# A change to a kernel

A Trainium2 kernel in raw Bass. Each change is traced through the code before it is run; then its result is given, and at the end why.

## The inputs

From the reference program:

~~~python
kernel_name = 'mk_seq_preln_d1_jaxref_r4_ec02d0'
~~~

The reference program's inputs, by name, type and shape:

~~~text
L0_attn_x: float32 [8, 1024, 256]
L0_attn_w_qkv: float32 [768, 256]
L0_attn_w_out: float32 [256, 256]
L0_attn_b_out: float32 [256]
L0_ffn_norm1_w: float32 [256]
L0_ffn_norm2_w: float32 [256]
L0_ffn_Wq: float32 [256, 256]
L0_ffn_Wdkv: float32 [128, 256]
L0_ffn_Wuk: float32 [256, 128]
L0_ffn_Wuv: float32 [256, 128]
L0_ffn_Wo: float32 [256, 256]
L0_ffn_ln_g: float32 [128]
L0_ffn_ln_b: float32 [128]
L0_ffn_gate_w: float32 [4, 256]
L0_ffn_gate_b: float32 [4]
L0_ffn_W1: float32 [4, 1024, 256]
L0_ffn_b1: float32 [4, 1024]
L0_ffn_W2: float32 [4, 256, 1024]
L0_ffn_b2: float32 [4, 256]
~~~

## The kernel

This version passes the check below. Parts that the changes do not touch are left out, as marked.

~~~python
from contextlib import ExitStack
import concourse.bass as bass
from concourse import mybir
P = 128
D = 256
HEADS, HD = 16, 16
LAT = 128
EXPERTS, HID = 4, 1024
B, T = 8, 1024
TT = T // P
DC = D // P
HC = HID // P
HALF = 512
GROUP = 4
GROUPS = HEADS // GROUP
VC = P // GROUP
PARTS = 3
TERMS = [(0, 0), (1, 0), (2, 0), (0, 1), (1, 1), (0, 2)]
STACK = len(TERMS) * HD
SCALE = 1.0 / 4.0
MASKED = -1e30
SLOTS = 3
UNROLL = 17
TILES = -(-(B * TT + EXPERTS - 1) // UNROLL) * UNROLL
GATHERED = 4
F32 = mybir.dt.float32
I32 = mybir.dt.int32
U32 = mybir.dt.uint32
BF16 = mybir.dt.bfloat16
ALU = mybir.AluOpType
ACT = mybir.ActivationFunctionType
AX_X = mybir.AxisListType.X
ROOT_GUESS = 0x5F3759DF
STEPS = []
for _h in range(2):
    for _kb in range(4 * _h + 4):
        _lo = max(_kb * P, _h * HALF)
        STEPS.append((_h, _kb, _lo, (_h + 1) * HALF - _lo))
NSTEP = len(STEPS)
NALL = GROUPS * NSTEP
UNITS = [("q", 0), ("k", 0), ("q", 1), ("k", 1)]
BEHIND = {0: [0, 1, 2, 3], 1: [0, 2, 1, 3]}
def closes(s):
    i = s % NSTEP
    return i == NSTEP - 1 or STEPS[i + 1][0] != STEPS[i][0]
def project_first(q):
    items = [(0, ("getx", q)), (0, ("table", 0, q)), (9, ("stat", 0, 0, q)), (10, ("stat", 0, 1, q)), (10, ("root", 0, q)),
             (11, ("norm", 0, 0, q)), (12, ("norm", 0, 1, q)), (13, ("turn", "xt0", 0, q)),
             (14, ("turn", "xt0", 1, q))]
    for n, u in enumerate(BEHIND[0]):
        at = (20, 24, 32, 36)[n]
        items += [(at, ("proj", 0, u, q)), (at + 1, ("split", 0, u, 0, 0, q)), (at + 1, ("swap", 0, u, q)),
                  (at + 1, ("sine", 0, u, q)), (at + 2, ("split", 0, u, 0, 1, q)), (at + 2, ("cosine", 0, u, q)),
                  (at + 2, ("split", 0, u, 1, 0, q)), (at + 3, ("parts", 0, u, 0, q)), (at + 3, ("split", 0, u, 1, 1, q)),
                  (at + 4, ("parts", 0, u, 1, q))]
    items += [(41, ("v", 0, 0, q)), (43, ("v", 0, 1, q))]
    return sorted(items, key=lambda x: x[0])
def project_second(q):
    items = [(0, ("turn", "yt0", 0, q)), (0, ("turn", "yt0", 1, q)), (1, ("table", 1, q)),
             (13, ("residual", q)), (15, ("op", 0, 0, q)), (15, ("op", 0, 1, q)),
             (16, ("stat", 1, 0, q)), (17, ("stat", 1, 1, q)), (18, ("root", 1, q)),
             (19, ("root", 4, q)), (20, ("norm", 1, 0, q)), (21, ("norm", 1, 1, q)),
             (22, ("turn", "xt1", 0, q)), (22, ("turn", "xt1", 1, q)), (23, ("lat", q)), (24, ("stat", 3, 0, q)),
             (24, ("stat", 3, 1, q)), (25, ("root", 3, q)), (26, ("norm", 3, 1, q)),
             (27, ("turn", "lt", 0, q)), (33, ("v", 1, 0, q)), (34, ("v", 1, 1, q))]
    for at, u in ((23, 0), (26, 2), (28, 1), (31, 3)):
        items += [(at, ("proj", 1, u, q)), (at + 1, ("swap", 1, u, q)), (at + 1, ("sine", 1, u, q)),
                  (at + 2, ("cosine", 1, u, q)), (at + 2, ("split", 1, u, 1, 0, q)), (at + 3, ("split", 1, u, 1, 1, q)),
                  (at + 4, ("parts", 1, u, 1, q))]
    return sorted(items, key=lambda x: x[0])
def finish(q):
    return [(1, ("turn", "yt1", 0, q)), (1, ("turn", "yt1", 1, q)), (2, ("op", 1, 0, q)), (2, ("op", 1, 1, q)),
            (3, ("stat", 2, 0, q)), (3, ("stat", 2, 1, q)), (4, ("root", 2, q)),
            (5, ("norm", 2, 0, q)), (6, ("norm", 2, 1, q)), (6, ("sum", q)), (7, ("turn", "xt2", 0, q)),
            (7, ("turn", "xt2", 1, q)), (8, ("gate", q)), (9, ("pick", q)), (10, ("oht", q)), (11, ("b2", 0, q)),
            (11, ("b2", 1, q)), (12, ("rows", q))]
LARGE = ()
def spread(own, others):
    items, done = [], 0
    for n, item in enumerate(own):
        upto = (n + 1) * len(others) // len(own)
        now = others[done:upto]
        if now and now[0][0] in LARGE:
            items.append(("begin", now[0]))
        items += [item] + now
        done = upto
    return items
def attention(a, q, beside):
    items = []
    beside = list(beside)
    for s in range(NALL):
        g, i = divmod(s, NSTEP)
        half = STEPS[i][0]
        own = [("num", a, s, pair, q) for pair in range(2)]
        if a == 0:
            per = 16 // (4 * half + 4)
            at = per * (i - 4 * half)
            own += [("den", a, g, n % GROUP, 4 * half + n // GROUP, q) for n in range(at, at + per)]
        if s >= 1:
            own.append(("pv", a, s - 1, q))
        if s >= 2 and closes(s - 2):
            own.append(("ot", a, (s - 2) // NSTEP, STEPS[(s - 2) % NSTEP][0], q))
        now = []
        while beside and beside[0][0] <= s:
            now.append(beside.pop(0)[1])
        items += spread(own, now)
    items += [("pv", a, NALL - 1, q), ("ot", a, GROUPS - 1, 1, q)]
    return items + [x for _, x in beside]
def maxima(g, q, at):
    return ([(at + n // 5, ("max", 1, g, n // TT, n % TT, q)) for n in range(GROUP * TT)]
            + [(at + 7, ("mx", 1, g, q)), (at + 7, ("maxrow", g, q))])
def merged(*lists):
    return sorted((x for items in lists for x in items), key=lambda x: x[0])
def second_attention(q, others):
    beside = [(0, ("group", 1, 1, q)), (NSTEP, ("group", 1, 2, q)), (2 * NSTEP, ("group", 1, 3, q))]
    for g in range(1, GROUPS):
        beside += maxima(g, q, NSTEP * (g - 1) + 2)
    return attention(1, q, merged(beside, others))
def items_of_start():
    alone = lambda part: [x for _, x in part]
    return (alone(project_first(0)) + [("group", 0, 0, 0)]
            + attention(0, 0, [(0, ("group", 0, 1, 0)), (NSTEP, ("group", 0, 2, 0)), (2 * NSTEP, ("group", 0, 3, 0))])
            + alone(project_first(1)) + [("group", 0, 0, 1)])
def items_of_loop():
    groups = [(0, ("group", 0, 1, 1)), (NSTEP, ("group", 0, 2, 1)), (2 * NSTEP, ("group", 0, 3, 1)),
              (3 * NSTEP, ("group", 1, 0, 0))]
    return (attention(0, 1, merged(finish(-1), project_second(0), groups, maxima(0, 0, 3 * NSTEP + 3)))
            + second_attention(0, merged(project_first(2), [(3 * NSTEP, ("group", 0, 0, 2))])))
def items_of_end():
    alone = lambda part: [x for _, x in part]
    return (alone(merged(finish(-1), project_second(0))) + [("group", 1, 0, 0)] + alone(maxima(0, 0, 0))
            + second_attention(0, []) + alone(finish(0)))
class Plan:
    USE_SLOT = ("turn", "proj", "swap", "v", "num", "den", "max", "op", "lat", "gate", "oht", "b2")
    def __init__(self, items):
        self.items = items
        self.first_of = {}
        def number(test):
            return {x: n for n, x in enumerate(x for x in items if test(x))}
        self.begun = {x[1] for x in items if x[0] == "begin"}
        uses = [x[1] if x[0] == "begin" else x for x in items if x not in self.begun]
        self.slot = {x: n for n, x in enumerate(x for x in uses if x[0] in self.USE_SLOT)}
        self.bank = number(lambda x: x[0] in ("ot", "mx"))
        self.pv = number(lambda x: x[0] == "pv")
        self.half = number(lambda x: x[0] == "pv" and closes(x[2]))
        self.unit = number(lambda x: x[0] == "proj")
        self.swap = number(lambda x: x[0] == "swap")
        self.cosine = number(lambda x: x[0] == "cosine")
        self.job = number(lambda x: x[0] == "split" and x[4] == 1)
        self.root = number(lambda x: x[0] == "root")
        self.normed = number(lambda x: x[0] == "norm" and x[2] == 1)
        self.pick = number(lambda x: x[0] == "pick")
        self.mx = number(lambda x: x[0] == "mx")
        self.getx = number(lambda x: x[0] == "getx")
        self.residual = number(lambda x: x[0] == "residual")
        self.table = number(lambda x: x[0] == "table")
        self.rows = number(lambda x: x[0] == "rows")
        self.at = {x: n for n, x in enumerate(items)}
        self.stacked, self.maxed, count, mcount = {}, {}, [0, 0], [0, 0]
        for x in items:
            if x[0] == "group":
                count[x[2] % 2] += 18 if x[1] == 0 else 9
                self.stacked[x[1:]] = count[x[2] % 2]
            if x[0] == "maxrow":
                mcount[x[1] % 2] += 1
                self.maxed[x[1:]] = mcount[x[1] % 2]
        self.stack_total, self.max_total = count, mcount
    def job_of(self, a, u, rotated, q):
        return self.job.get(("split", a, u, rotated, 1, q))
    def last_before(self, kind_test, item):
        n = self.at[item]
        found = [x for x in self.items[:n] if kind_test(x)]
        return found[-1] if found else None
def build(nc, x, wqkv, wout, bout, norms, wq, wdkv, wuk, wuv, wo, lnp, gate, gate_b, w1, b1, w2, b2,
          cos, sin, perm, ident_f, ident_b, mask_b, before, starts, tile_ids, token_ids, no_token, zero_row, zeros, out):
    rows = nc.dram_tensor("rows", ((B + 1) * T + 1, 2 * D), F32, kind="Internal").ap()
    chosen = nc.dram_tensor("chosen", (B + 1, P, TT, EXPERTS), F32, kind="Internal").ap()
    build_sequences(nc, x, wqkv, wout, bout, norms, wq, wdkv, wuk, wuv, wo, lnp, gate, gate_b, b2,
                    cos, sin, perm, ident_f, ident_b, mask_b, zeros, rows, chosen)
    build_experts(nc, rows, chosen, norms, w1, b1, w2, ident_f, before, starts, tile_ids, token_ids, no_token,
                  zero_row, out)
def build_sequences(nc, x, wqkv, wout, bout, norms, wq, wdkv, wuk, wuv, wo, lnp, gate, gate_b, b2,
                    cos, sin, perm, ident_f, ident_b, mask_b, zeros, rows, chosen):
    scratch = nc.dram_tensor("head_parts", (6, HEADS, PARTS, HD, T), BF16, kind="Internal").ap()
    max_scratch = nc.dram_tensor("max_parts", (2, PARTS, GROUP, T), BF16, kind="Internal").ap()
    with ExitStack() as ctx:
        def sb(name, shape, dt=F32):
            return ctx.enter_context(nc.sbuf_tensor(name, shape, dt))
        def sem(name):
            return ctx.enter_context(nc.semaphore(name))
        slots = [ctx.enter_context(nc.psum_tensor(f"slot{i}", [P, 2 * HALF], F32)) for i in range(SLOTS)]
        o_bank = ctx.enter_context(nc.psum_tensor("o_bank", [P, HALF], F32))
        t_bank = ctx.enter_context(nc.psum_tensor("t_bank", [P, HALF], F32))
        wqkv_sb = sb("wqkv_sb", [P, DC, 3 * D])
        wout_sb = sb("wout_sb", [P, DC, D])
        wq_sb = sb("wq_sb", [P, DC, D])
        wdkv_sb = sb("wdkv_sb", [P, DC, LAT])
        wuk_sb = sb("wuk_sb", [P, D])
        wuv_sb = sb("wuv_sb", [P, D])
        wo_sb = sb("wo_sb", [P, DC, D])
        gate_sb = sb("gate_sb", [P, DC, EXPERTS])
        bout_sb = sb("bout_sb", [P, D])
        gate_b_sb = sb("gate_b_sb", [P, EXPERTS])
        norms_sb = sb("norms_sb", [P, 2, DC])
        ln_sb = sb("ln_sb", [P, 2])
        b2_sb = sb("b2_sb", [EXPERTS, D])
        perm_sb = sb("perm_sb", [P, 2, P])
        idf = sb("idf", [P, P])
        idb = sb("idb", [P, P], BF16)
        mask_sb = sb("mask_sb", [P, 2, P], BF16)
        table_sb = sb("table_sb", [P, 2, T])
        xs = sb("xs", [P, TT, D])
        y0 = sb("y0", [P, TT, D])
        xn = sb("xn", [P, TT, D])
        zs = sb("zs", [P, TT, D])
        xt = sb("xt", [P, DC, T])
        tmp = sb("tmp", [P, 4 * T])
        qs = [tmp[:, 0:T], tmp[:, T:2 * T]]
        y0t = tmp[:, 0:DC * T].rearrange("p (c n) -> p c n", c=DC)
        cosq = tmp[:, 2 * T:3 * T]
        rot = tmp[:, 3 * T:4 * T]
        rest = sb("rest", [P, T])
        parts = sb("parts", [P, 2, PARTS, T], BF16)
        vs = [sb(f"vs{a}", [P, TT, HEADS, HD + 1]) for a in range(2)]
        plain = sb("plain", [P, 2, 2, GROUP * T], BF16)
        turned = sb("turned", [P, 2, 2, GROUP * T], BF16)
        xin = plain[:, 0, 0, :].bitcast(F32).rearrange("p (t d) -> p t d", t=TT)
        prob = sb("prob", [P, 2, GROUP * HALF])
        o_sb = sb("o_sb", [P, 2, HALF])
        sums = sb("sums", [P, TT, HEADS])
        recip = sb("recip", [P, 16])
        stats = sb("stats", [P, TT, 6])
        mv = sb("mv", [P, TT, 2])
        t8 = sb("t8", [P, 6, TT])
        xn_flat = xn[:].rearrange("p t d -> p (t d)")
        latn, latt = xn_flat[:, 0:T], xn_flat[:, T:2 * T]
        maxes = sb("maxes", [P, GROUP * TT])
        mrow = sb("mrow", [GROUP * TT, 2, P])
        mpart = sb("mpart", [GROUP * TT, PARTS, P], BF16)
        logits = sb("logits", [P, TT, EXPERTS])
        top = sb("top", [P, TT])
        onehot = sb("onehot", [P, TT, EXPERTS])
        oht = rest[0:EXPERTS, :]
        s_const = sem("s_const")
        values_padded = sem("values_padded")
        ones_written = sem("ones_written")
        slot_filled = [sem(f"slot_filled{i}") for i in range(SLOTS)]
        slot_drained = [sem(f"slot_drained{i}") for i in range(SLOTS)]
        v_step = sem("v_step")
        x_landed = sem("x_landed")
        residual_landed = sem("residual_landed")
        table_landed = sem("table_landed")
        normed = sem("normed")
        bias_added = sem("bias_added")
        cos_done = sem("cos_done")
        rot_done = sem("rot_done")
        split_done = sem("split_done")
        onehot_ready = sem("onehot_ready")
        parts_out = [sem(f"parts_out{i}") for i in range(2)]
        stack_in = [sem(f"stack_in{i}") for i in range(2)]
        pv_done = sem("pv_done")
        o_drained = sem("o_drained")
        t_filled = sem("t_filled")
        t_drained = sem("t_drained")
        max_split = sem("max_split")
        max_out = sem("max_out")
        max_in = [sem(f"max_in{i}") for i in range(2)]
        rows_out = sem("rows_out")
        in_loop = ([v_step, x_landed, residual_landed, table_landed, normed, bias_added,
                    cos_done, rot_done, split_done, onehot_ready, pv_done, o_drained, t_filled, t_drained,
                    max_split, max_out, rows_out] + slot_filled + slot_drained + parts_out + stack_in + max_in)
        consts = [(wqkv_sb, wqkv), (wout_sb, wout), (wq_sb, wq), (wdkv_sb, wdkv), (wuk_sb, wuk), (wuv_sb, wuv),
                  (wo_sb, wo), (gate_sb, gate), (bout_sb, bout), (gate_b_sb, gate_b), (norms_sb, norms),
                  (ln_sb, lnp), (b2_sb, b2), (perm_sb, perm), (idf, ident_f), (idb, ident_b), (mask_sb, mask_b),
                  (xs, zeros), (xn, zeros), (zs, zeros)]
        with nc.Block(no_gpsimd_drain=True) as block:
            @block.sync
            def _(sp):
                for dst, src in consts:
                    sp.dma_start(dst[:], src).then_inc(s_const, 16)
                sp.wait_ge(s_const, 16 * len(consts))
            @block.vector
            def _(dve):
                for a in range(2):
                    nc.vector.memset(vs[a][:, :, :, HD:HD + 1], 1.0).then_inc(values_padded, 1)
                nc.vector.memset(o_bank[:], 0.0).then_inc(values_padded, 1)
                dve.wait_ge(values_padded, 3)
            @block.gpsimd
            def _(pool):
                for par in range(2):
                    nc.gpsimd.memset(turned[STACK:STACK + PARTS, par, 1, :], 1.0).then_inc(ones_written, 1)
                pool.wait_ge(ones_written, 2)
        def run(items, b):
            plan = Plan(items)
            def filled(eng, key):
                n = plan.slot[key]
                eng.wait_ge(slot_filled[n % SLOTS], n // SLOTS + 1)
                return slots[n % SLOTS]
            def wait_drained(eng, key):
                n = plan.slot[key]
                eng.wait_ge(slot_drained[n % SLOTS], n // SLOTS + 1)
            def drained(key):
                return slot_drained[plan.slot[key] % SLOTS]
            def wait_normed(eng, which, q):
                eng.wait_ge(normed, plan.normed[("norm", which, 1, q)] + 1)
            def x_of(q):
                return x[bass.ds(b + q, 1)].rearrange("b (t p) d -> p (b t) d", p=P)
            def unit_before(n):
                return next(k for k, m in plan.unit.items() if m == n - 2)
            with nc.Block(no_gpsimd_drain=True) as block:
                @block.sync
                def _(sp):
                    def load_stack(dst, row, g, side, par):
                        h0 = GROUP * g
                        at = 0
                        for term in ([[0, 1, 2], [0, 1], [0]] if side == 0 else [[0], [0], [0], [1], [1], [2]]):
                            n = len(term) * HD
                            src = scratch[row, h0:h0 + GROUP, term[0]:term[-1] + 1].rearrange("h t d n -> (t d) h n")
                            sp.dma_start(dst[at:at + n, :].rearrange("p (h n) -> p h n", h=GROUP),
                                         src).then_inc(stack_in[par], 16)
                            at += n
                    out_count = [0, 0]
                    for item in items:
# ... lines 324 to 349 left out
                        elif kind == "group":
                            a, g = item[1:3]
                            par = g % 2
                            prior = plan.last_before(lambda k: k[0] == "pv" and k[2] // NSTEP % 2 == par
                                                     and k[2] % NSTEP == NSTEP - 2, item)
                            if prior:
                                sp.wait_ge(pv_done, plan.pv[prior] + 1)
# ... lines 357 to 367 left out
                        elif kind == "maxrow":
# ... lines 369 to 375 left out
                            sp.wait_ge(max_out, 16 * PARTS * (n + 1))
                            sp.dma_start(turned[STACK:STACK + PARTS, par, 0, :].rearrange("p (h n) -> p h n", h=GROUP),
                                         max_scratch[par]).then_inc(max_in[par], 16)
                        elif kind == "rows":
# ... lines 380 to 405 left out
                def _(pe):
                    def take(key):
                        n = plan.slot[key]
                        if n >= SLOTS:
                            pe.wait_ge(slot_drained[n % SLOTS], n // SLOTS)
                        return slots[n % SLOTS]
                    def give(key, ins):
                        ins.then_inc(slot_filled[plan.slot[key] % SLOTS], 1)
                    def part_of(key, part, n):
                        if key not in plan.begun:
                            return range(n)
                        return range(n // 2) if part == 0 else range(n // 2, n)
                    def turn(key, part):
                        what, c, q = key[1:]
# ... lines 420 to 424 left out
                        elif what == "lt":
                            wait_normed(pe, 3, q)
                            src = lambda t: latn[:, t * P:(t + 1) * P]
                        else:
                            if what == "xt1":
                                wait_normed(pe, 1, q)
                            elif what == "xt2":
                                wait_normed(pe, 2, q)
                            else:
                                last_ot = plan.last_before(lambda k: k[0] == "ot" and k[1] == 1, key)
                                if last_ot:
# ... lines 436 to 442 left out
                    def project(key, part):
                        a, u, q = key[1:]
                        tensor, blk = UNITS[u]
                        if a == 1 and tensor == "k":
                            wait_drained(pe, ("turn", "lt", 0, q))
                        else:
                            for c in range(DC):
                                wait_drained(pe, ("turn", f"xt{a}", c, q))
                        slot = take(key)
                        for half in part_of(key, part, 2):
# ... lines 453 to 455 left out
                            elif a == 1:
                                pairs = [(wq_sb[:, c, blk * P:(blk + 1) * P], xt[:, c, cols]) for c in range(DC)]
                            else:
                                at = (tensor == "k") * D + blk * P
                                pairs = [(wqkv_sb[:, c, at:at + P], xt[:, c, cols]) for c in range(DC)]
                            for c, (w, r) in enumerate(pairs):
                                last = nc.tensor.matmul(slot[:, cols], w, r, start=c == 0, stop=c == len(pairs) - 1)
                        if part:
                            give(key, last)
                    def swap(key):
                        a, u, q = key[1:]
                        wait_drained(pe, ("proj", a, u, q))
                        slot = take(key)
                        for half in range(2):
                            cols = slice(half * HALF, (half + 1) * HALF)
                            last = nc.tensor.matmul(slot[:, cols], perm_sb[:, a, :], qs[plan.swap[key] % 2][:, cols],
                                                    start=True, stop=True)
                        give(key, last)
                    def token_rows(key, part, l, w, width):
                        slot = take(key)
                        per = 2 * HALF // width
                        first = per * key[-2] if isinstance(key[-2], int) else 0
                        for i in part_of(key, part, per):
                            n = len(w)
                            for c in range(n):
                                last = nc.tensor.matmul(slot[:, i * width:(i + 1) * width], l(c, first + i), w[c],
                                                        start=c == 0, stop=c == n - 1)
                        if part:
                            give(key, last)
                    def channels(c, t):
                        return xt[:, c, t * P:(t + 1) * P]
                    def head(buf, par, side, j, rows_):
                        return buf[0:rows_, par, side, j * T:(j + 1) * T]
                    for item in items:
# ... lines 490 to 499 left out
                        elif kind == "v":
                            if item[1] == 0:
                                token_rows(item, part, channels, [wqkv_sb[:, c, 2 * D:3 * D] for c in range(DC)], D)
                            else:
                                wait_drained(pe, ("turn", "lt", 0, q))
                                token_rows(item, part, lambda c, t: latt[:, t * P:(t + 1) * P], [wuv_sb[:]], D)
                        elif kind == "op":
# ... lines 507 to 509 left out
                            if a == 0:
                                token_rows(item, part, lambda c, t: y0t[:, c, t * P:(t + 1) * P],
                                           [wout_sb[:, c, :] for c in range(DC)], D)
                            else:
                                token_rows(item, part, channels, [wo_sb[:, c, :] for c in range(DC)], D)
                        elif kind == "lat":
# ... lines 516 to 533 left out
                        elif kind == "b2":
                            wait_drained(pe, ("oht", q))
                            token_rows(item, part, lambda c, t: oht[:, t * P:(t + 1) * P], [b2_sb[:]], D)
                        elif kind == "num":
                            a, s, pair = item[1:4]
                            g, i = divmod(s, NSTEP)
                            half, kb, lo, w = STEPS[i]
                            diagonal = lo == kb * P
                            rows_ = STACK + PARTS * a
                            if i == 0 and pair == 0:
                                if a == 0 and (a, g, q) in plan.stacked:
                                    pe.wait_ge(stack_in[g % 2], 16 * plan.stacked[(a, g, q)])
# ... lines 546 to 552 left out
                            for k in range(2):
                                j = 2 * pair + k
                                dst = slot[:, k * HALF:k * HALF + w]
                                last = nc.tensor.matmul(
# ... lines 557 to 561 left out
                            give(item, last)
                        elif kind == "den":
                            g, j, qb = item[2:5]
                            slot = take(item)
# ... lines 566 to 570 left out
                        elif kind == "max":
# ... lines 572 to 576 left out
                            lhs = head(turned, g % 2, 0, j, STACK)[:, qb * P:(qb + 1) * P]
                            for at in range(0, w, HALF):
                                end = min(at + HALF, w)
                                nc.tensor.matmul(slot[:, at:end], lhs, head(turned, g % 2, 1, j, STACK)[:, at:end],
                                                 start=True, stop=end < w)
                            last = nc.tensor.matmul(slot[:, w - P:w], idb[:], mask_sb[:, 1, :], start=False, stop=True)
                            give(item, last)
                        elif kind == "pv":
                            a, s = item[1:3]
                            g, i = divmod(s, NSTEP)
                            half, kb, lo, w = STEPS[i]
                            for pair in range(2):
                                wait_drained(pe, ("num", a, s, pair, q))
                            n = sum(m < plan.pv[item] for m in (plan.pv[k] for k in plan.half))
                            if kb == 0 and n >= 1:
                                pe.wait_ge(o_drained, n)
                            for j in range(GROUP):
                                last = nc.tensor.matmul(
                                    o_bank[32 * j:32 * j + HD + 1, lo - half * HALF:HALF],
                                    vs[a][:, kb, GROUP * g + j, :],
                                    prob[:, plan.pv[item] % 2, j * HALF:j * HALF + w],
                                    start=kb == 0, stop=closes(s), tile_position=(0, 32 * j))
                            last.then_inc(pv_done, 1)
                        elif kind == "ot":
                            a, g, half = item[1:4]
                            n = plan.half[("pv", a, NSTEP * g + (3 if half == 0 else NSTEP - 1), q)]
                            pe.wait_ge(o_drained, n + 1)
                            if plan.bank[item] >= 1:
# ... lines 605 to 609 left out
                        elif kind == "mx":
                            wait_drained(pe, ("max", 1, item[2], GROUP - 1, TT - 1, q))
                            if plan.bank[item] >= 1:
                                pe.wait_ge(t_drained, plan.bank[item])
                            nc.tensor.transpose(t_bank[0:GROUP * TT, 0:P], maxes[:, :], idf[:]).then_inc(t_filled, 1)
                @block.scalar
                def _(act):
                    for item in items:
# ... lines 618 to 631 left out
                        elif kind == "v" and item[1] == 0:
                            h = item[2]
                            slot = filled(act, item)
                            nc.scalar.activation(vs[0][:, 4 * h:4 * h + 4, :, 0:HD],
                                                 slot[:].rearrange("p (t h d) -> p t h d", t=4, h=HEADS),
                                                 ACT.Copy).then_inc(drained(item), 1)
                        elif kind == "num":
                            s, pair = item[2:4]
                            w = STEPS[s % NSTEP][3]
                            n = plan.pv[("pv", item[1], s, q)]
                            if pair == 0 and n >= 2:
                                act.wait_ge(pv_done, n - 1)
                            slot = filled(act, item)
                            dst = prob[:, n % 2, 2 * pair * HALF:(2 * pair + 2) * HALF]
                            nc.scalar.activation(dst.rearrange("p (h n) -> p h n", h=2)[:, :, 0:w],
                                                 slot[:].rearrange("p (h n) -> p h n", h=2)[:, :, 0:w],
                                                 ACT.Exp, scale=SCALE).then_inc(drained(item), 1)
                        elif kind == "den":
                            g, j, qb = item[2:5]
                            slot = filled(act, item)
                            h = GROUP * g + j
                            nc.scalar.activation(slot[:], slot[:], ACT.Exp, scale=SCALE,
                                                 accum_out=sums[:, qb, h:h + 1]).then_inc(drained(item), 1)
# ... lines 655 to 671 left out
                def _(dve):
                    steps = [0]
                    def link(ins):
                        steps[0] += 1
                        ins.then_inc(v_step, 1)
                        dve.wait_ge(v_step, steps[0])
                    def token_stats(which, part, q):
                        if which == 0 and part == 0:
                            dve.wait_ge(x_landed, 16 * (plan.getx[("getx", q)] + 1))
                        src = {0: lambda t: xin[:, t, :], 1: lambda t: xs[:, t, :], 2: lambda t: zs[:, t, :],
                               3: lambda t: latn[:, t * P:(t + 1) * P]}[which]
                        for t in range(4 * part, 4 * part + 4):
                            ins = nc.vector.bn_stats(stats[:, t, :], src(t))
                        link(ins)
                        for t in range(4 * part, 4 * part + 4):
                            ins = nc.vector.bn_aggr(mv[:, t, :], stats[:, t, :])
                        link(ins)
                    def root(item):
                        which = item[1]
                        eps = 1e-6 if which in (2, 4) else 1e-5
                        if which == 4:
                            link(nc.vector.tensor_tensor(t8[:, 3, :], mv[:, :, 1], t8[:, 2, :], ALU.mult))
                            link(nc.vector.tensor_tensor(t8[:, 3, :], t8[:, 3, :], t8[:, 2, :], ALU.mult))
                            src = t8[:, 3, :]
                        elif which == 2:
                            link(nc.vector.tensor_tensor(t8[:, 3, :], mv[:, :, 0], mv[:, :, 0], ALU.mult))
                            link(nc.vector.tensor_tensor(t8[:, 3, :], t8[:, 3, :], mv[:, :, 1], ALU.add))
                            src = t8[:, 3, :]
                        else:
                            src = mv[:, :, 1]
                        dst = t8[:, 4 if which in (2, 4) else 2, :]
                        a, h = t8[:, 0, :], t8[:, 5, :]
                        link(nc.vector.tensor_scalar(a, src, eps, None, ALU.add))
# ... lines 705 to 714 left out
                    def norm(item):
# ... lines 716 to 730 left out
                        elif which == 2:
                            for t in tiles:
                                ins = nc.vector.tensor_scalar(xn[:, t, :], zs[:, t, :], t8[:, 4, t:t + 1], None, ALU.mult)
                        else:
                            for t in range(TT):
                                ins = nc.vector.tensor_scalar(latn[:, t * P:(t + 1) * P], latn[:, t * P:(t + 1) * P],
                                                              mv[:, t, 0:1], t8[:, 2, t:t + 1], ALU.subtract, ALU.mult)
                        if part == 1:
                            ins.then_inc(normed, 1)
                            wait_normed(dve, which, q)
                        else:
                            link(ins)
                    def split(item):
# ... lines 744 to 746 left out
                        par = job % 2
                        src = rot if rotated else qs[n % 2]
                        if not second:
                            if not rotated:
# ... lines 751 to 754 left out
                            link(nc.vector.tensor_tensor(rest[:], src, parts[:, par, 0, :], ALU.subtract))
                        else:
                            link(nc.vector.tensor_copy(parts[:, par, 1, :], rest[:]))
                            nc.vector.tensor_tensor(parts[:, par, 2, :], rest[:], parts[:, par, 1, :],
                                                    ALU.subtract).then_inc(split_done, 1)
                            dve.wait_ge(split_done, job + 1)
                    for item in items:
# ... lines 762 to 768 left out
                        elif kind == "turn" and item[1] != "xt0":
# ... lines 770 to 773 left out
                            elif what in ("xt1", "xt2"):
                                ins = nc.vector.tensor_scalar(xt[:, c, :], slot[:], norms_sb[:, int(what[2]) - 1, c:c + 1],
                                                              None, ALU.mult)
                            else:
                                dst = y0t if what == "yt0" else xt
                                ins = nc.vector.tensor_copy(dst[:, c, :], slot[:])
                            ins.then_inc(drained(item), 1)
# ... lines 781 to 811 left out
                        elif kind in ("op", "b2"):
                            h = item[-2]
                            if kind == "op" and item[1] == 0 and h == 0:
                                dve.wait_ge(bias_added, plan.residual[("residual", q)] + 1)
                            dst = zs if kind == "op" and item[1] == 1 else xs
                            slot = filled(dve, item)
                            part = dst[:, 4 * h:4 * h + 4, :].rearrange("p t d -> p (t d)")
# ... lines 819 to 843 left out
                        elif kind == "max":
# ... lines 845 to 847 left out
                            if prior and j == 0 and qb == 0:
                                dve.wait_ge(t_filled, plan.bank[prior] + 1)
                            at = j * TT + qb
                            nc.vector.reduce_max(maxes[:, at:at + 1], slot[:, 0:(qb + 1) * P],
                                                 AX_X).then_inc(drained(item), 1)
                        elif kind == "mx":
                            n = plan.mx[item]
                            dve.wait_ge(t_filled, plan.bank[item] + 1)
                            if n >= 1:
                                dve.wait_ge(max_out, 16 * PARTS * n)
                            nc.vector.tensor_scalar(mrow[:, 0, :], t_bank[0:GROUP * TT, 0:P], -1.0, None,
                                                    ALU.mult).then_inc(t_drained, 1)
                            dve.wait_ge(t_drained, plan.bank[item] + 1)
# ... lines 861 to 870 left out
                        elif kind == "ot":
                            a, g, half = item[1:4]
                            rc = recip[:].rearrange("p (t h) -> p t h", t=4)
                            turned_o = t_bank[:].rearrange("p (t h c) -> p t h c", t=4, h=GROUP)
                            dve.wait_ge(t_filled, plan.bank[item] + 1)
                            if a == 0:
                                wait_drained(dve, ("den", 0, g, GROUP - 1, 4 * half + 3, q))
                                link(nc.vector.reciprocal(rc, sums[:, 4 * half:4 * half + 4, GROUP * g:GROUP * (g + 1)]))
                            else:
                                link(nc.vector.reciprocal(rc.unsqueeze(3), turned_o[:, :, :, HD:HD + 1]))
                            dst = (xn if a else y0)[:, 4 * half:4 * half + 4, :].rearrange("p t (h d) -> p t h d", h=HEADS)
                            nc.vector.tensor_tensor(dst[:, :, GROUP * g:GROUP * (g + 1), :], turned_o[:, :, :, 0:HD],
                                                    rc.unsqueeze(3).to_broadcast([P, 4, GROUP, HD]),
                                                    ALU.mult).then_inc(t_drained, 1)
            for s in in_loop:
# ... lines 886 to 891 left out
def build_experts(nc, rows, chosen, norms, w1, b1, w2, ident_f, before, starts, tile_ids, token_ids, no_token,
                  zero_row, out):
    table = nc.dram_tensor("token_of_slot", (P * TILES, 1), U32, kind="Internal").ap()
    out_rows = out.rearrange("b t d -> (b t) d")
    NT = B * TT
    with ExitStack() as ctx:
        def sb(name, shape, dt=F32):
            return ctx.enter_context(nc.sbuf_tensor(name, shape, dt))
        def sem(name):
            return ctx.enter_context(nc.semaphore(name))
        def pb(name, shape):
            return ctx.enter_context(nc.psum_tensor(name, shape, F32))
# ... lines 904 to 978 left out
            def _(pe):
                pe.wait_ge(s_const, 16 * (len(consts) + 1))
                oh_flat = oh[:].rearrange("p t e -> p (t e)")
                nc.tensor.matmul(h_ps[:, 0:NT * EXPERTS], before_sb[:, 0, :], oh_flat, start=True, stop=True)
                nc.tensor.matmul(h_ps[:, HALF:HALF + NT * EXPERTS], before_sb[:, 1, :], oh_flat,
                                 start=True, stop=True).then_inc(ranked, 1)
# ... lines 985 to 987 left out
                def link(ins):
                    steps[0] += 1
                    ins.then_inc(d_step, 1)
                    dve.wait_ge(d_step, steps[0])
# ... lines 992 to 1030 left out
            def _(pool):
                pool.wait_ge(placed, 1)
                pool.wait_ge(table_cleared, 32)
                for t in range(NT):
                    pool.indirect_dma_start(table, bass.IndirectOffsetOnAxis(ap=place[:, t:t + 1], axis=0),
                                            token_ids_sb[:, t:t + 1], None).then_inc(scattered, 16)
        in_loop = ([now_ready, x_turned, x_drained, h_made, h_drained, h_turned, ht_drained, y_made, y_added])
        def over_rounds(r, i, n):
            return r * (16 * len(range(i, UNROLL, GATHERED))) + 16 * n
# ... lines 1040 to 1043 left out
                    def gather(k):
                        if k >= GATHERED:
                            pool.wait_ge(y_added, k - GATHERED + 1)
                        pool.indirect_dma_start(
                            xg[:, k % GATHERED, :], None, rows,
                            bass.IndirectOffsetOnAxis(ap=now[:, k:k + 1], axis=0)).then_inc(gathered[k % GATHERED], 16)
                    def store(k):
                        pool.wait_ge(y_added, k + 1)
                        pool.indirect_dma_start(
                            out_rows, bass.IndirectOffsetOnAxis(ap=now_out[:, k:k + 1], axis=0),
                            yo[:, k % GATHERED, :], None, bounds_check=B * T - 1,
                            oob_is_err=False).then_inc(stored[k % GATHERED], 16)
# ... lines 1056 to 1068 left out
                    def turn_x(k):
                        pe.wait_ge(gathered[k % GATHERED], over_rounds(r, k % GATHERED, k // GATHERED + 1))
                        if k >= 2:
                            pe.wait_ge(x_drained, k - 1)
                        for c in range(DC):
                            last = nc.tensor.transpose(x_ps[k % 2][:, c * P:(c + 1) * P],
                                                       xg[:, k % GATHERED, c * P:(c + 1) * P], idf[:])
                        last.then_inc(x_turned, 1)
                    def hidden(k, e):
                        pe.wait_ge(x_drained, k + 1)
                        if k >= 1:
                            pe.wait_ge(h_drained, k)
                        for half in range(2):
                            for c in range(DC):
                                w = w1_sb[:, bass.ds(e, 1), c * HID + half * HALF:c * HID + (half + 1) * HALF]
                                last = nc.tensor.matmul(h_ps[:, half * HALF:(half + 1) * HALF],
                                                        xgt[:, k % 2, c * P:(c + 1) * P],
                                                        w.rearrange("p e n -> p (e n)"), start=c == 0, stop=c == DC - 1)
                        last.then_inc(h_made, 1)
                    def turn_h(k):
                        pe.wait_ge(h_drained, k + 1)
                        if k >= 1:
                            pe.wait_ge(ht_drained, k)
                        for c in range(HC):
                            last = nc.tensor.transpose(ht_ps[:, c, :], hs[:, k % 2, c * P:(c + 1) * P], idf[:])
                        last.then_inc(h_turned, 1)
                    def outputs(k, e):
                        pe.wait_ge(ht_drained, k + 1)
                        if k >= 2:
                            pe.wait_ge(y_added, k - 1)
                        for c in range(HC):
                            w = w2_sb[:, bass.ds(e, 1), c * D:(c + 1) * D]
                            last = nc.tensor.matmul(y_ps[k % 2][:, 0:D], hst[:, k % 2, c, :],
                                                    w.rearrange("p e n -> p (e n)"), start=c == 0, stop=c == HC - 1)
                        last.then_inc(y_made, 1)
# ... lines 1104 to 1119 left out
                    def move_x(k):
                        act.wait_ge(x_turned, k + 1)
                        if k >= 2:
                            act.wait_ge(h_made, k - 1)
                        for c in range(DC):
                            ins = nc.scalar.activation(xgt[:, k % 2, c * P:(c + 1) * P], x_ps[k % 2][:, c * P:(c + 1) * P],
                                                       ACT.Copy, scale=norms_sb[:, 1, c:c + 1])
                        ins.then_inc(x_drained, 1)
# ... lines 1128 to 1158 left out
def kernel(L0_attn_x, L0_attn_w_qkv, L0_attn_w_out, L0_attn_b_out, L0_ffn_norm1_w, L0_ffn_norm2_w, L0_ffn_Wq,
# ... lines 1160 to 1165 left out
    def chunked(w):
        w = np.asarray(w)
        return np.ascontiguousarray(w.T.reshape(-1, P, w.shape[0]).transpose(1, 0, 2))
    def columns(v):
        v = np.asarray(v)
        v = v.reshape(*v.shape[:-1], -1, P)
        return np.ascontiguousarray(np.moveaxis(v, -1, 0))
    def every_partition(v):
        return np.ascontiguousarray(np.broadcast_to(np.asarray(v), (P, np.asarray(v).shape[-1])))
    f32 = np.float32
    half = HD // 2
# ... lines 1177 to 1191 left out
    ident = np.eye(P, dtype=f32)
    at = np.arange(P)
    keys_first = np.where(at[:, None] > at[None, :], MASKED, 0.0)
    mask = np.stack([keys_first, keys_first.T], 1)
    before = np.stack([at[:, None] < at[None, :], np.ones((P, P), bool)], 1).astype(f32)
    NT = B * TT
    token_ids = (T + at[:, None] + P * np.arange(NT)[None, :]).astype(np.uint32)
    W1, W2 = np.asarray(L0_ffn_W1), np.asarray(L0_ffn_W2)
    arrays = {
# ... lines 1201 to 1219 left out
    for name, a in arrays.items():
        arrays[name] = a = np.ascontiguousarray(a)
        args[name] = nc.dram_tensor("in_" + name, a.shape, mybir.dt.from_np(a.dtype), kind="ExternalInput").ap()
    out = nc.dram_tensor("out_x", (B, T, D), F32, kind="ExternalOutput").ap()
# ... lines 1224 to 1227 left out
~~~

## The check

Each version is built for the chip and then run in the instruction-level simulator with its race detector on. The run must end, and the outputs must be finite and agree with the reference within bounds. A version can fail by a data race, a semaphore race, a deadlock, NaN or inf, wrong values, a read of memory that it has not written, or a refusal by the build. The simulator fills memory that was never written with NaN and refuses most reads of bytes that still belong to an earlier tile. The race detector takes semaphore waits and drains, with what follows from them, as order. Queue order serves between TensorE's matmuls and transposes, except in the row-tile case below; on another engine it does not order a compute instruction's write after an earlier compute instruction's read, whatever the distance. It also counts as data races, when nothing orders them, two engines on one PSUM bank and 32-partition quadrant, reads included; two matmuls from different row tiles of one tiling mode into one bank and quadrant; and two Pool instructions in which different Q7 cores both read or both write the same 16 partitions, the cores being counted from each operand's start partition. A wait on an engine's compute instruction covers its earlier compute instructions. Most reads of SBUF or PSUM bytes last written under another tensor's name are refused, padding included.

## Change 1, to the kernel above

~~~diff
--- before.py
+++ after.py
@@ -91,15 +91,23 @@
     for s in range(NALL):
         g, i = divmod(s, NSTEP)
         half = STEPS[i][0]
-        own = [("num", a, s, pair, q) for pair in range(2)]
+        own = [("num", a, s, 0, q)]
+        if i == NSTEP - 1:
+            own.append(("num", a, s, 1, q))
         if a == 0:
             per = 16 // (4 * half + 4)
             at = per * (i - 4 * half)
-            own += [("den", a, g, n % GROUP, 4 * half + n // GROUP, q) for n in range(at, at + per)]
+            dens = [("den", a, g, n % GROUP, 4 * half + n // GROUP, q) for n in range(at, at + per)]
+            early = per if i == NSTEP - 1 else per // 2
+            own += dens[:early]
         if s >= 1:
             own.append(("pv", a, s - 1, q))
         if s >= 2 and closes(s - 2):
             own.append(("ot", a, (s - 2) // NSTEP, STEPS[(s - 2) % NSTEP][0], q))
+        if i < NSTEP - 1:
+            own.append(("num", a, s, 1, q))
+        if a == 0:
+            own += dens[early:]
         now = []
         while beside and beside[0][0] <= s:
             now.append(beside.pop(0)[1])
~~~

### Trace

1. The diff has one file and one hunk pair, all in `attention`.
   - `own` starts with num pair 0; pair 1 follows at once only when `i == NSTEP - 1`.
   - The dens are cut at `early`: `per` on the last step, otherwise `per // 2`. They use PSUM slots, `plain` and `sums`.
   - `pv` and `ot` keep their conditions but now precede pair 1 and the late dens on other steps. They touch `prob`, `o_bank`, `t_bank`, `pv_done`.
   - The numbering of `slot_filled` and `slot_drained` follows the new order.

2. Is any item lost or doubled? STEPS has 4 + 8 = 12 entries. Half 0 gives per = 4, early = 2 and at = 0, 4, 8, 12. Half 1 gives per = 2, early = 1 and at = 0..14. At i = 11, early = 2 and `dens[2:]` is empty. Each group still has 16 dens per half and 24 nums. `len(own)` per step is unchanged, so `spread` keeps its cut positions.

3. Slot ring at the start of attention with base N. Step 0 is now num0 N, den N+1, den N+2, num1 N+3, den N+4, den N+5. num1 takes the slot of num0 and waits for `n // SLOTS` drains, counting that of num0. `take`, `filled` and `drained` all read the same `plan.slot`, so each fill follows the previous drain. ACT and DVE increments on one `slot_drained` are chained by the PE's take, so no two compete for a count.

4. Does `prob` stay safe, since only pair 0 waits? ACT at num(s,0) runs `act.wait_ge(pv_done, n - 1)`, which means pv n-2 is complete. For s = 2 that is pv 0, now issued in step 1 before num(1,1). Pair 1 of s = 2 writes the same parity later in ACT's stream, behind that wait. pv(1) on PE meanwhile reads the other parity. For s = 47 it waits for pv 45, issued in step 46. Closed.

5. Can pv(s-1) wait on something behind it? It needs both drains of step s-1. num(s-1,1) is in step s-1, before num(s,0) and pv(s-1), as are its late dens. ACT's waits before that drain concern pv(s-3) and, where a half closes, at most pv(s-2), both earlier in the list. On every printed path a wait names an earlier list item, so no cycle arises. The lines 861 to 870, which may hold the drain of `o_bank`, are left out. `pv` with kb == 0 at s = 4 is issued in step 5, after the closing pv(3) of step 4, so the printed order of `o_drained` use is as before.

6. The dangerous place is the group reload. SP waits for the pv whose `k[2] % NSTEP == NSTEP - 2`, and then overwrites `plain` or `turned` of that parity. That wait must cover every stack read of steps 0..11. pv(10) is issued in step 11. Are num(11,1) and the dens of step 11 ahead of it? At i = 11 the order is num0, num1, den, den, pv(10). The special cases put them there. The pair 1 and late dens of step 10 are in step 10, earlier still. PE matmuls complete in program order, as the Trainium skill states on its TensorE page, so the increment of pv(10) implies those reads ended. Group 2, listed in step 12, finds pv(10). Group 3 in step 24 finds pv(22). group(1,1) in second_attention's step 0 finds pv(46) of a = 0. All closed.

7. Stack arrival: the wait stands at `i == 0 and pair == 0`. num pair 0 is still first in step 0, 12, 24, 36, so dens and the later pair 1 sit behind it on PE.

8. Does DVE's `ot` see all its sums? It waits for den (3, 4*half + 3), n = 15. In half 0 that is the last late den of step 3, while ot comes in step 5. In half 1 it is the last early den of step 11, while ot comes in step 13. ACT's earlier dens are covered by that wait.

9. Banks and side work. `ot` and `mx` share `t_bank` through `plan.bank`, renumbered from the list. ot falls in i = 1 and 5, mx of a second-attention group in i = 9 and the loop's first in i = 10, so their order does not move. A pv into `o_bank` between a slot's two num instructions touches another bank, and all four j use row tile 0. Inputs to side items such as `turn` keep their own waits; part of `turn` is left out, but the relative order of the side list is unchanged.

10. Weighing: the riskiest access is SP's reload of the stacks against the last step's num and den reads. It is held by `if i == NSTEP - 1` together with `early = per if i == NSTEP - 1`. The second is `prob` pair 1, held by the wait at pair 0. No fault was met, so the forecast is a pass, with the left-out lines the remaining doubt.

Verdict before the run: it passes the check (chance of passing: 93 in 100).

### Result

The version passed the check.

## Why change 1 passed

A near version failed with a data race:

~~~text
RaceCondition: Single-core race (core 0)
READ(plain) without proper synchronization with prior op WRITE(plain) that updates stack_in0 to 304, but this READ only waited on stack_in0 >= 288. The prior op is SDMA packets on HWDGE queue of SP (qSPDynamicHW) engines 0,1,2,3,4,5,6,7,8,9,10,11,12,13,14,15 (#83 on engine 0).
Prior Instruction I-184 :  SP DMACopy wait:S[slot_filled1]>=1 out=[dt.bfloat16@plain_set:[[16384, 48], [1024, 4], [1, 1024]]] in=[dt.bfloat16@head_parts_set+393216:[[1024, 48], [49152, 4], [1, 1024]]] queue=qSPDynamicHW mode=Copy oob_is_err=True cce_op=AluOpType.bypass single_packet=False ant_dge_precooked=True  update:S[stack_in0]+=16
[cut]
~~~

From that version to this one:

~~~diff
--- before.py
+++ after.py
@@ -93,16 +93,20 @@
         half = STEPS[i][0]
         own = [("num", a, s, 0, q)]
+        if i == NSTEP - 1:
+            own.append(("num", a, s, 1, q))
         if a == 0:
             per = 16 // (4 * half + 4)
             at = per * (i - 4 * half)
             dens = [("den", a, g, n % GROUP, 4 * half + n // GROUP, q) for n in range(at, at + per)]
-            own += dens[:per // 2]
+            early = per if i == NSTEP - 1 else per // 2
+            own += dens[:early]
         if s >= 1:
             own.append(("pv", a, s - 1, q))
         if s >= 2 and closes(s - 2):
             own.append(("ot", a, (s - 2) // NSTEP, STEPS[(s - 2) % NSTEP][0], q))
-        own.append(("num", a, s, 1, q))
+        if i < NSTEP - 1:
+            own.append(("num", a, s, 1, q))
         if a == 0:
-            own += dens[per // 2:]
+            own += dens[early:]
         now = []
         while beside and beside[0][0] <= s:
~~~

The easiest place to break is the reload of a group's stacks. For `group`, SP waits for the pv whose `k[2] % NSTEP == NSTEP - 2`. For group 2 that is pv(10), which PE issues in step 11, so every stack read of step 11 must stand ahead of pv(10) on PE.

The lines `if i == NSTEP - 1:` with `own.append(("num", a, s, 1, q))`, and `early = per if i == NSTEP - 1 else per // 2`, give num0, num1, den, den, pv(10). Matmuls complete in program order (Trainium skill, TensorE page), and a wait on an engine's compute instruction covers its earlier compute instructions.

The near version had num0, den, pv(10), num1, den in step 11. Its last two items read after the increment that releases SP. The message fits: 288 = 16 * 18 is group 0 fully loaded, and 304 is the first DMA of the next load with that parity. The source offset 393216 = 8 * 49152 is head 8, where group 2 starts. The message does not name the reader; it is likely the late den of step 11.

The deciding rule, that pv(NSTEP - 2) must follow all stack reads of its group, comes from the code.

The trace in hindsight. The forecast was right. Step 6 decided it: it found the pv that SP waits for and put both nums and both dens of step 11 ahead of it. Its pairs recount correctly for step 12 with pv(10) and step 24 with pv(22). The pair of second attention with pv(46) of a = 0 holds only in `items_of_loop`; `items_of_end` has no a = 0 attention, so group(1, 1) there finds no prior pv and needs none.

Step 1 is false in "one hunk pair": the diff has one hunk. Step 9 is loose in "between a slot's two num instructions": the two nums of a step each take their own slot, and pv falls between those two items, never inside one slot's fill.

Step 6 rests partly on left-out operand lines of num and den; the near message confirms a late read of `plain`. Step 5 guesses at waits where a half closes, in left-out lines. The pass settles that doubt for the simulator; no chip run is shown.

To carry over. When matmuls are moved past an instruction whose semaphore releases a buffer for reloading, check the last step of each group, and confirm that every read of that buffer is still issued before the signalling matmul.
